# A change to a kernel

A Trainium2 kernel in Tile. Each change is traced through the code before it is run; then its result is given, and at the end why.

## The inputs

The reference program's inputs, by name, type and shape:

~~~text
L0_attn_x: float32 [2, 1024, 256]
L0_attn_Wq: float32 [256, 256]
L0_attn_bq: float32 [256]
L0_attn_Wk: float32 [256, 64]
L0_attn_bk: float32 [64]
L0_attn_Wv: float32 [256, 64]
L0_attn_bv: float32 [64]
L0_attn_Wo: float32 [256, 256]
L0_attn_bo: float32 [256]
L0_ffn_w_gate: int8 [256, 1024]
L0_ffn_w_up: int8 [256, 1024]
L0_ffn_w_down: int8 [1024, 256]
L0_ffn_s_gate: float32 [1024]
L0_ffn_s_up: float32 [1024]
L0_ffn_s_down: float32 [256]
L1_attn_Wq: float32 [256, 2048]
L1_attn_Wk: float32 [256, 2048]
L1_attn_Wv: float32 [256, 2048]
L1_attn_Wa: float32 [256, 16]
L1_attn_ba: float32 [16]
L1_attn_Wb: float32 [256, 16]
L1_attn_bb: float32 [16]
L1_attn_Wg: float32 [256, 2048]
L1_attn_Wo: float32 [2048, 256]
L1_attn_conv_q_w: float32 [2048, 1, 4]
L1_attn_conv_q_b: float32 [2048]
L1_attn_conv_k_w: float32 [2048, 1, 4]
L1_attn_conv_k_b: float32 [2048]
L1_attn_conv_v_w: float32 [2048, 1, 4]
L1_attn_conv_v_b: float32 [2048]
L1_attn_ln_w: float32 [128]
L1_attn_ln_b: float32 [128]
L1_ffn_up_weight: float32 [1024, 256]
L1_ffn_down_weight: float32 [256, 1024]
L1_ffn_up_scale: float32 [1024]
L1_ffn_down_scale: float32 [256]
L1_ffn_output_scale: float32 [1]
~~~

## The kernel

This version passes the check below. Parts that the changes do not touch are left out, as marked.

~~~python
from contextlib import ExitStack
from functools import partial
from itertools import chain
import numpy as np
import concourse.bass as bass
import concourse.tile as tile
from concourse import mybir
from concourse._compat import with_exitstack
F32 = mybir.dt.float32
F32R = mybir.dt.float32r
I8 = mybir.dt.int8
I32 = mybir.dt.int32
# ... lines 13 to 15 left out
PSUM = bass.MemoryType.PSUM
P = 128
B, T, E = 2, 1024, 256
NT = B * T // P
# ... lines 20 to 25 left out
H, DK, KS = 16, 128, 4
SCALE = DK ** -0.5
HP = 2
NS = H // HP
HT = 512
HC = HT // P
# ... lines 32 to 34 left out
U = HP * HC
EPS = 1e-5
NEG = -1e30
def constants():
    i, j = np.arange(P)[:, None], np.arange(P)[None, :]
    ident = (i == j).astype(np.float32)
    freqs = (np.float32(10000.0) ** (-(2.0 * np.arange(D // 2, dtype=np.float32)) / D)).astype(np.float32)
    theta = np.arange(1, T + 1, dtype=np.float32)[:, None] * freqs
    cos, sin = np.cos(theta).astype(np.float32), np.sin(theta).astype(np.float32)
    cosT = np.tile(np.concatenate([cos, cos], 1).T, (P // D, 1))
    sinT = np.tile(np.concatenate([-sin, sin], 1).T, (P // D, 1))
    causal = np.where(j <= i, 0.0, NEG).astype(np.float32)
    idl = np.broadcast_to(np.eye(SB, dtype=np.float32), (P, SB, SB))
    ib = np.tile(np.eye(BL, dtype=np.float32), (Q, 1))
    pat = np.zeros((P, G), np.float32)
    for g in range(G):
        pat[ROW * g + 3 * D : ROW * g + 3 * D + 2, g] = 1.0
    return {
# ... lines 53 to 55 left out
        "c_ident": ident,
        "c_rope": np.stack([cosT, sinT], axis=1),
        "c_mask": np.stack([ident, causal.T], axis=1),
    }
LEAD, SETTLE = 1.7, 0.28
SPLIT = 0.75
NEXT = 3
DELAY = 7
FSTEP = 3
GBUFS = 3
AHEAD = 4
# ... lines 67 to 75 stand in the diff
    def link(self, made):
        if self.strict and self.last is not None:
            self.tc.add_manual_dep(
                made.ins, self.last.ins.name,
                mybir.DependencyInfo(mybir.DependencyClass.NoSync, mybir.DependencyReason.DATA), reason="order",
            )
        self.last = made
        self.count += 1
        return made
def delta_rule(
    tc, a, w1d, xs, ident, load_tokens, store_tokens, mm3, sub_low, rsqrt, layernorm, open_pool, gx, gates, halves,
    before, out, up_scale, down_scale, te,
):
# ... lines 89 to 91 left out
    early = open_pool(left, "dearly", "left", 2)
    conv_pool = open_pool(left, "dconv", "left")
    x2 = open_pool(cols, "dx", "left", 2)
    pools = {}
    dram = left.enter_context(tc.tile_pool(name="ddram", bufs=2, space=bass.MemoryType.DRAM))
    ps_p = open_pool(left, "ps_p", "left", 2, PSUM)
    ps_m = open_pool(left, "ps_m", "left", 2, PSUM)
    def open_late():
        pools["late"] = open_pool(right, "dlate", "right", 2)
        pools["w"] = open_pool(outer, "dw", "right")
        for name, bufs in (("c", 2), ("t", 1), ("l", 1)):
            pools[name] = open_pool(right, "ps_" + name, "right", bufs, PSUM)
# ... lines 104 to 107 left out
    def half_tile(pool, tag, bufs):
        return pool.tile([P, HT], F32, name=tag, tag=tag, bufs=bufs)
    def bank(pool, tag, name):
        return pool.tile([P, HT], F32, name=name, tag=tag)
    def q4(t):
        return t.rearrange("p (c t) -> p c t", t=P)
    cw = load(a["conv_w"], [P, 3, H, KS], "cw")
    cb = load(a["conv_b"], [P, 3, H], "cb")
    lnw = load(a["ln_w"], [P, 1], "lnw")
    lnb = load(a["ln_b"], [P, 1], "lnb")
    nc.vector.tensor_scalar(lnw, lnw, -0.5, None, ALU.mult)
    nc.vector.tensor_scalar(lnb, lnb, 0.5, None, ALU.mult)
    X = cst.tile([3 * BL, 2 * U, 2 * BL], F32, name="X", tag="X")
    nc.gpsimd.memset(X, 0.0)
    lo = cst.tile([P, 2 * U, BL], F32, name="lo", tag="lo")
    dt = cst.tile([P, 2 * U, BL], F32, name="dt", tag="dt")
# ... lines 124 to 126 left out
    halos = cst.tile([P, 3, H, KS - 1], F32, name="halos", tag="halos")
    ends = cst.tile([P, 3, H, KS - 1], F32, name="ends", tag="ends")
    def decay(hi, hd, which, tag):
        t = half_tile(early if tag == "da" else pools["w"], tag, 2)
        nc.sync.dma_start(out=t, in_=halves[hi]["dec"][which, hd].partition_broadcast(P))
        return t
    def weights(m, s):
        w = []
        for part in range(2):
            pool, name = pools["w"] if m == "g" else x2, f"w{m}{part}"
            t = pool.tile([P, 2, HP * P], F32R, name=name, tag=name, bufs=2 if m == "k" else 1)
            nc.sync.dma_start(
                out=t.bitcast(F32),
                in_=w1d[m, part][:, s * HP * P : (s + 1) * HP * P].rearrange("(k p) f -> p k f", p=P),
            )
# ... lines 142 to 148 stand in the diff
    def project(m, i, h):
        hi, s = place(i)
        if h == 0 and ("w" + m) not in st[i]:
            st[i]["w" + m] = weights(m, s)
        wh, wl = st[i]["w" + m]
        xh, xl = halves[hi]["xh"], halves[hi]["xl"]
        pp = bank(ps_p, "p", "pp")
        hs = slice(h * P, (h + 1) * P)
        for k in range(2):
            mm3(pp, wh[:, k, hs], wl[:, k, hs], xh[:, k, :], xl[:, k, :], k == 0, k == 1)
        return pp
    def carry(n):
        nc.gpsimd.memset(ends[:, n], 0.0)
        for d in range(1, KS):
            part = early.tile([P, H, KS - 1], F32, name="part", tag="tmp")
            w = cw[:, n, :, KS - 1 - d : KS - d].to_broadcast([P, H, d])
            nc.gpsimd.tensor_mul(part[:, :, 0:d], halos[:, n, :, KS - 1 - d :], w)
            nc.gpsimd.tensor_add(ends[:, n, :, 0:d], ends[:, n, :, 0:d], part[:, :, 0:d])
    def conv(m, i, h, bufs, pp):
# ... lines 168 to 212 stand in the diff
                te.link(nc.tensor.matmul(pkk[:, t], lhsT=k[:, t], rhs=k[:, t], start=True, stop=True))
            nc.vector.scalar_tensor_tensor(
# ... lines 215 to 221 stand in the diff
        else:
            st[i]["d1"] = st[i - 1]["d1"]
        for q in range(Q):
            r = slice(q * BL, (q + 1) * BL)
            nc.sync.dma_start(
                out=st[i]["d1"][q, n * U : (n + 1) * U].rearrange("u j t -> j u t"), in_=lt[r, :, r]
            )
    def split_block(i):
        t = early.tile([P, 2 * SB * SB], F32, name="ll", tag="ll", bufs=1)
        b = lambda n: t[:, n * SB * SB : (n + 1) * SB * SB].rearrange("p (j t) -> p j t", t=SB)
        return b(0), b(1), t
    def blocks(i, psum):
        NB = Q * 2 * U
        ll, tt, dd = split_block(i)
        d1 = st[i]["d1"]
        for h in range(2):
            r = slice(h * SB, (h + 1) * SB)
            nc.sync.dma_start(
                out=ll[h * NB : (h + 1) * NB], in_=d1.rearrange("q u j t -> (q u) j t")[:, r, r]
            )
        nc.sync.dma_start(out=tt.rearrange("p c r -> p (c r)"), in_=a["c_idl"])
        for q in range(Q):
# ... lines 244 to 249 stand in the diff
            n, m = j + 1, SB - 1 - j
            tmp = early.tile([P, 64], F32, name="tmp", tag="tmp")
            tm = tmp[:, 0 : n * m].rearrange("p (c r) -> p c r", r=m)
            nc.vector.tensor_mul(
# ... lines 254 to 260 stand in the diff
            out=d2_.rearrange("h q u c r -> (h q u) (c r)"), in_=tt.rearrange("p c r -> p (c r)")
        )
        for q in range(Q):
            for h in range(2):
                o = q * BL + h * SB
                nc.sync.dma_start(
                    out=dt[o : o + SB, :, h * SB : (h + 1) * SB], in_=d2_[h, q].rearrange("u c r -> c u r")
                )
# ... lines 269 to 275 stand in the diff
        with tc.high_priority():
# ... lines 277 to 300 stand in the diff
        p1 = bank(*psum, "p1").rearrange("p (u t) -> p u t", t=BL)
        with tc.high_priority():
# ... lines 303 to 389 stand in the diff
        for c in chunks:
            for h in range(HP):
                n = (c - c1) * HP + h
                oc, r1 = o[:, c, h, :], rs[:, n : n + 1]
                how = (NORM if i < last else NORM_LAST)[n]
                if how == "A":
                    nc.scalar.activation(oc, oc, AF.Identity, bias=nb[:, n : n + 1], scale=r1)
# ... lines 397 to 405 stand in the diff
            y = half_tile(pools["late"], "y", 1)[:, 0 : nc_ * P]
            nc.scalar.activation(pt, pt, AF.Identity, bias=lnb, scale=lnw)
            nc.vector.scalar_tensor_tensor(y, st[i]["gt", h][:, t1], 1.0, pt, ALU.add, ALU.mult)
            yh = pools["late"].tile([P, HT], F32R, name="yh", tag="yh", bufs=2)[:, 0 : nc_ * P]
            yl = pools["late"].tile([P, HT], F32R, name="yl", tag="yl", bufs=2)[:, 0 : nc_ * P]
# ... lines 411 to 418 stand in the diff
                    t = slice((c0 + c) * P, (c0 + c + 1) * P)
                    yh, yl = ys[h]
                    mm3(pf[:, c, :], yh[:, t], yl[:, t], wo[0][:, h, :], wo[1][:, h, :], h == 0, h == HP - 1)
            xc = x[:, c1 + c0 : c1 + c0 + 2, :]
            nc.vector.tensor_add(xc, pf, xc)
# ... lines 424 to 448 stand in the diff
            for h in range(HP):
                r = slice(h * P, (h + 1) * P)
                te.link(nc.tensor.matmul(
                    pr[:, r], lhsT=st[i]["v", h][:, t], rhs=ident, start=True, stop=(M is None), is_transpose=True
                ))
# ... lines 454 to 468 stand in the diff
                keep = dict(tag="S", bufs=NS) if c == HC - 1 else dict(tag="M")
                Mn = pools["late"].tile([P, HP * P], F32, name="M", **keep)
                for h in range(HP):
                    r = slice(h * P, (h + 1) * P)
# ... lines 473 to 484 stand in the diff
                if M is not None:
                    te.link(nc.tensor.matmul(po[:, r], lhsT=st[i]["q", h][:, t], rhs=M[:, r], start=True, stop=False))
                te.link(nc.tensor.matmul(
                    po[:, r], lhsT=st[i]["at", h][:, t], rhs=wc[:, r], start=(M is None), stop=True
# ... lines 489 to 505 stand in the diff
        for n in range(4):
            k, c = n // 2, n % 2 * HT
# ... lines 508 to 529 stand in the diff
            if hi == ends:
                x = halves[hi]["x"]
            else:
                x = ring("x2l", [P, HC, E], F32, gx)
                nc.sync.dma_start(
                    out=x, in_=xs[hi * HT : (hi + 1) * HT, :].rearrange("(n p) e -> p n e", p=P)
                )
            for n in range(0, nc_, 2):
                if hi == ends:
                    while not halves[hi].get("done", 0) > c0 + n:
                        yield 0.5
                pt = bank(ps_p, "p", "pt").rearrange("p (k t) -> p k t", k=2)
                for k in range(2):
                    for i in range(2):
                        te.link(nc.tensor.transpose(
                            pt[:, k, i * P : (i + 1) * P], x[:, c0 + n + i, k * P : (k + 1) * P], ident
                        ))
                t = slice(n * P, (n + 2) * P)
                nc.scalar.copy(xh[:, :, t], pt)
                for k in range(2):
                    sub_low(nc.vector, xl[k][:, t], pt[:, k, :], xh[:, k, t])
                yield 0.5
            po = [bank(pools["l"], "l", "po")[:, w_], bank(ps_m, "m", "po")[:, w_]]
            for f in range(NF + 1):
                if f < NF:
                    ph = bank(ps_p, "p", "ph")[:, w_]
                    for k in range(2):
# ... lines 557 to 563 stand in the diff
                    yield 0.86 * nc_ / HC
                if f > 0:
                    g = f - 1
# ... lines 567 to 573 stand in the diff
            for d in range(2):
                nc.scalar.activation(ys[d][:, w_], po[d], AF.Copy, scale=down_scale[:, d : d + 1])
            for n in range(0, nc_, 2):
                pt = bank(ps_p, "p", "pt").rearrange("p (c e) -> p c e", e=E)
                for i in range(2):
                    for d in range(2):
                        t = slice((n + i) * P, (n + i + 1) * P)
                        te.link(nc.tensor.transpose(pt[:, i, d * P : (d + 1) * P], ys[d][:, t], ident))
                xc = x[:, c0 + n : c0 + n + 2, :]
                nc.vector.tensor_add(xc, pt, xc)
# ... lines 584 to 653 stand in the diff
def tile_two_layers(ctx: ExitStack, tc: tile.TileContext, a, out):
    nc = tc.nc
    te = InLine(tc)
    const = ctx.enter_context(tc.tile_pool(name="const", bufs=1))
    drams = ctx.enter_context(tc.tile_pool(name="drams", bufs=1, space=bass.MemoryType.DRAM))
    xs = drams.tile([B * T, E], F32, name="xs", tag="xs")
    def load(pool, src, shape, dtype=F32, name=None, eng=None):
        t = pool.tile(shape, dtype, name=name, tag=name)
        (eng or nc.sync).dma_start(out=t, in_=src)
# ... lines 663 to 669 left out
    ident = load(const, a["c_ident"], [P, P], name="ident")
    def load_tokens(pool, n, count, bufs=1, tag="xtok"):
        t = pool.tile([P, count, E], F32, name="xtok", tag=tag, bufs=bufs)
        nc.sync.dma_start(out=t, in_=xs[n * P : (n + count) * P, :].rearrange("(n p) e -> p n e", p=P))
        return t
    def store_tokens(dst, n, t):
        nc.sync.dma_start(out=dst[n * P : (n + t.shape[1]) * P, :].rearrange("(n p) e -> p n e", p=P), in_=t)
    def rsqrt(y, var, v, t, eps=EPS, eng=None):
        nc.vector.tensor_scalar(v, var, eps, None, ALU.add)
        nc.vector.tensor_scalar(t.bitcast(I32), v.bitcast(I32), 1, None, ALU.logical_shift_right)
        nc.vector.tensor_scalar(y.bitcast(I32), t.bitcast(I32), -1, 0x5F3759DF, ALU.mult, ALU.add)
        for _ in range(3):
            if eng is None:
                nc.vector.tensor_mul(t, y, y)
                nc.vector.scalar_tensor_tensor(t, t, -0.5, v, ALU.mult, ALU.mult)
                nc.vector.scalar_tensor_tensor(y, t, 1.5, y, ALU.add, ALU.mult)
            else:
                eng.tensor_mul(t, y, y)
                eng.tensor_mul(t, t, v)
                eng.tensor_scalar(t, t, -0.5, 1.5, ALU.mult, ALU.add)
                eng.tensor_mul(y, y, t)
    def layernorm(pool, x, t0, n, tag="ln"):
        m = pool.tile([P, n, 11], F32, name=tag, tag=tag)
        for i in range(n):
            nc.vector.bn_stats(m[:, i, 5:11], x[:, t0 + i, :])
            nc.vector.bn_aggr(m[:, i, 0:2], m[:, i, 5:11])
        rsqrt(m[:, :, 2], m[:, :, 1], m[:, :, 3], m[:, :, 4])
        for i in range(n):
            nc.vector.tensor_scalar(
                x[:, t0 + i, :], x[:, t0 + i, :], m[:, i, 0:1], m[:, i, 2:3], ALU.subtract, ALU.mult
            )
    def transpose_split(psum, tag, x, hi, lo, n, col):
        pt = psum.tile([P, 2, 2 * P], F32, name="pt", tag=tag)
        for k in range(2):
            for i in range(2):
                te.link(nc.tensor.transpose(pt[:, k, i * P : (i + 1) * P], x[:, n + i, k * P : (k + 1) * P], ident))
        nc.scalar.copy(hi[:, :, col : col + 2 * P], pt)
        sub_low(nc.vector, lo[:, :, col : col + 2 * P], pt, hi[:, :, col : col + 2 * P])
    def mm3(out, lhi, llo, rhi, rlo, k0=True, k1=True):
        te.link(nc.tensor.matmul(out, lhsT=lhi, rhs=rhi, start=k0, stop=False))
        te.link(nc.tensor.matmul(out, lhsT=lhi, rhs=rlo, start=False, stop=False))
        te.link(nc.tensor.matmul(out, lhsT=llo, rhs=rhi, start=False, stop=k1))
# ... lines 712 to 717 left out
    w1d = {}
    def split_weights(pool):
        for m in "kqvgo":
            for part in range(2):
                shape = [H * P, E] if m == "o" else [E, H * P]
                w1d[m, part] = drams.tile(shape, F32, name=f"w1{m}{part}", tag=f"w1{m}{part}")
# ... lines 724 to 746 left out
    def open_pool(group, name, side, bufs=1, space=bass.MemoryType.SB):
        return group.enter_context(tc.tile_pool(name=name, bufs=bufs, side=side, space=space))
    halves = [dict() for _ in range(2 * B)]
    def gates(hi, raw, psum):
# ... lines 751 to 754 left out
        ge = hv["ge"] = gx.tile([P, H, HC], F32, name="ge", tag="ge")
        dec = hv["dec"] = drams.tile([2, H, HT], F32, name=f"dec{hi}", tag=f"dec{hi}")
        bank = lambda name: psum[0].tile([P, HT], F32, name=name, tag=psum[1])
# ... lines 758 to 772 left out
        nc.scalar.activation(ab, pab, AF.Sigmoid, bias=bab)
# ... lines 774 to 787 left out
        dg = raw()[0:H, 0 : H * HC].rearrange("h (g c) -> h g c", c=HC)
# ... lines 789 to 793 left out
        te.link(nc.tensor.matmul(pe, lhsT=ones, rhs=dg.rearrange("h g c -> h (g c)"), start=True, stop=True))
# ... lines 795 to 878 left out
    def project(b, m, half, xs):
        xh, xl = xs
        c0, nr = m * P, (P, P, 64)[m]
        c = slice(half * 512, half * 512 + 512)
        tt = []
        pp = ps_s.tile([P, 2, 512], F32, name="pp", tag="s")
        for r in range(2):
            w0 = c0 + r * 320
            for k in range(2):
                n = P if r else nr
                mm3(pp[0:n, r, :], whi[:, k, w0 : w0 + n], wlo[:, k, w0 : w0 + n],
                    xh[:, k, :], xl[:, k, :], k == 0, k == 1)
            t = work.tile([P, 512], F32, name="t", tag="t", bufs=4)
            nc.vector.scalar_tensor_tensor(
                t[0:nr], pp[0:nr, r, :], bqk[0:nr, 2 * m + r : 2 * m + r + 1], rope[0:nr, r, c], ALU.add, ALU.mult
            )
            tt.append(t)
        if m == 2:
            if half == 0:
                pool, tag, bufs = (work2, "es", 4) if b == 0 else (work, "xf", 1)
                vts[b] = pool.tile([P, 2, 512], F32, name="vt", tag=tag, bufs=bufs)
            nc.scalar.activation(vts[b][:, half, :], pp[:, 1, :], AF.Identity, bias=bqk[:, 5:6])
        t = tt[0]
        eng = nc.vector if b == 0 and m != 1 else nc.gpsimd
        eng.tensor_add(t[0:nr], t[0:nr], tt[1][0:nr])
        hi = work.tile([P, 512], F32R, name="hi", tag="hi")
        lo = work.tile([P, 512], F32R, name="lo", tag="lo")
        nc.scalar.copy(hi[0:nr], t[0:nr])
        sub_low(eng, lo[0:nr], t[0:nr], hi[0:nr])
        hf, lf = hi.bitcast(F32), lo.bitcast(F32)
        if m < 2:
            for s, src in enumerate((hf, hf, lf)):
                nc.sync.dma_start(
                    out=qds[b][m][:, :, s * D : s * D + D, c].rearrange("k g r t -> (k g) r t"), in_=src
                )
        else:
            for s, src in enumerate((hf, lf, hf)):
                nc.sync.dma_start(out=kds[b][:, s * D : s * D + D, c], in_=src[0:64, :])
# ... lines 917 to 928 left out
        for c0 in range(0, T, T // nh):
# ... lines 930 to 1050 left out
    def layer_out(b, ih):
        for n in range(4 * ih, 4 * ih + 4):
            po = ps_e.tile([P, E], F32, name="po", tag="e")
            for k in range(2):
                te.link(nc.tensor.matmul(
                    po, lhsT=yTs[b, k][:, n * P : (n + 1) * P], rhs=wout["w"][:, k, :], start=(k == 0), stop=(k == 1)
# ... lines 1057 to 1060 left out
    def first_pass():
        for b in range(B):
# ... lines 1063 to 1069 left out
            for kv in range(HKV):
# ... lines 1071 to 1078 left out
                if b + 1 < B and kv >= NEXT:
# ... lines 1080 to 1082 left out
                    if n < 2:
                        if half == 0:
                            clear_rows(b + 1, n)
                        xs = xcols[b + 1][half]
# ... lines 1087 to 1095 left out
    def second_pass():
        late = []
# ... lines 1098 to 1114 left out
    def open_ffn(group):
        wfp = open_pool(group, "wffn", "right")
        tiles = []
# ... lines 1118 to 1130 left out
        def new(tag, shape, bufs, dtype=F32):
            return pool.tile(shape, dtype, name=tag, tag=tag, bufs=bufs)
        def block(n):
# ... lines 1134 to 1137 left out
            hs = []
            po = [ps_o.tile([P, E], F32, name="po", tag="o") for _ in range(2)]
            for f in range(NF + 2):
                if f < NF:
# ... lines 1142 to 1150 left out
                    h, hh, hl = (
# ... lines 1152 to 1182 left out
        def run(blocks):
            for n in blocks:
                yield from block(n)
        gpool = open_pool(gate_group, "graw", "right", GBUFS)
        def gate0():
            return gates(0, lambda t=F32: gpool.tile([P, HT], t, name="graw", tag="graw"), (ps_h, "h"))
# ... lines 1189 to 1222 left out
    for _ in part0:
# ... lines 1224 to 1226 left out
    def rest():
        yield from ffn0(range(TB, NT, 2))
        ffn_group.close()
        l0.close()
# ... lines 1231 to 1293 left out
~~~

## The check

Each version is built for the chip and then run in the instruction-level simulator with its race detector on. The run must end, and the outputs must be finite and agree with the reference within bounds. A version can fail by a data race, a semaphore race, a deadlock, NaN or inf, wrong values, a read of memory that it has not written, or a refusal by the build. The simulator fills memory that was never written with NaN and refuses most reads of bytes that still belong to an earlier tile. Tile gives a tile its slot at its first write; tiles of one tag take their slots in the order in which the code first writes them, while other ready work may be reordered; a deadlock over slots is found when the kernel is built.

## Change 1, to the kernel above

~~~diff
--- before.py
+++ after.py
@@ -67,9 +67,38 @@
 START = 29
 RAW = 4
 NORM, NORM_LAST = 'PDAPDAPD', 'DDADADAA'
-KEYS, OTHERS, FIRST_OTHERS, RECUR, RESTS, GATES, LEVELS, TAIL = 4.8, 10.8, 15.2, 9.6, 4.4, 3.1, 24.2, 1.7
-FFN0, FFN1, FFN1_LAST, FFN1_TAIL = 15.0, 2.0, 8.0, 1.0
-LEVEL_STEPS = 7.0, 1.5, 1.5, 3.0, 1.7, 2.7, 0.509, 2.908
+UNIT, GAP = 120, 10
+AT_ROWS, AT_QUERIES, AT_KC, AT_GATE, AT_SCORES = 1, 31, (42, 52), 61, (71, 81)
+AT_KEYS, AT_DECAY, AT_TRIANGLE = 91, 113, (131, 141, 146)
+AT_BLOCKS, BLOCK_STEP = (44, 52), 3.5
+AT_LEVELS = 43, 53, 73, 83, 103, 113, 132, 142
+AT_FFN = 24
+AT_FINISH, AT_FINISH_LAST, AT_HALF = (41, 51, 101, 111), (31, 41, 71, 76), ((22, 30, 46), (12, 18, 36))
+FFN0, FFN1, FFN1_LAST, FFN1_TAIL = 7.6, 22.0, 27.0, 40.0
+class Places:
+    def __init__(self, te):
+        self.te, self.streams, self.count, self.held = te, [], 0, 0
+    def add(self, gen, at, base=None, share=None, chain=False):
+        self.count += 1
+        self.streams.append([at, self.count, gen, at if base is None else base, share, chain])
+    def run(self, end, idle=()):
+        while True:
+            due = sorted(p for p in self.streams if p[0] < end)
+            if not due:
+                return
+            p = due[0]
+            if p[5] and self.te.count < self.held + 4:
+                p = next((o for o in due if o[4]), p)
+            before = self.te.count
+            w = next(p[2], None)
+            if w is None:
+                self.streams.remove(p)
+            elif p[4]:
+                p[0] += w * UNIT / p[4]
+            else:
+                p[0] = max(p[0], p[3] + w)
+            if p[5] and self.te.count > before:
+                self.held = self.te.count
 class InLine:
     def __init__(self, tc):
         self.tc, self.strict, self.last, self.count = tc, False, None, 0
@@ -142,7 +171,7 @@
             w.append(t)
         return w
     st = [dict() for _ in range(B * 2 * NS)]
-    tails, state = [], [None] * NS
+    state, lines = [None] * NS, Places(te)
     last = B * 2 * NS - 1
     def place(i):
         return divmod(i, NS)
@@ -168,45 +197,48 @@
         hi, s = place(i)
         n, hd = "qkv".index(m), s * HP + h
         acc = half_tile(early if m == "k" else conv_pool, m, bufs)
-        nc.scalar.activation(
-            acc, pp, AF.Identity, bias=cb[:, n, hd : hd + 1], scale=cw[:, n, hd, KS - 1 : KS]
-        )
-        if hi % 2 == 0:
-            nc.scalar.copy(halos[:, n, hd, :], pp[:, HT - KS + 1 :])
-        for d in range(1, KS):
-            nc.vector.scalar_tensor_tensor(
-                acc[:, d:], pp[:, 0 : HT - d], cw[:, n, hd, KS - 1 - d : KS - d], acc[:, d:], ALU.mult, ALU.add
-            )
+        with tc.high_priority():
+            nc.scalar.activation(
+                acc, pp, AF.Identity, bias=cb[:, n, hd : hd + 1], scale=cw[:, n, hd, KS - 1 : KS]
+            )
+            if hi % 2 == 0:
+                nc.scalar.copy(halos[:, n, hd, :], pp[:, HT - KS + 1 :])
+            for d in range(1, KS):
+                nc.vector.scalar_tensor_tensor(
+                    acc[:, d:], pp[:, 0 : HT - d], cw[:, n, hd, KS - 1 - d : KS - d], acc[:, d:], ALU.mult, ALU.add
+                )
         if hi % 2:
             if s == 0 and h == 0:
                 carry(n)
             nc.vector.tensor_add(acc[:, 0 : KS - 1], acc[:, 0 : KS - 1], ends[:, n, hd, :])
         nc.scalar.activation(acc, acc, AF.Silu)
         st[i][m, h] = acc
-    def keys(i):
+    def keys(i, t0):
         hi, s = place(i)
         col = halves[hi]["col"]
-        lt = early.tile([P, U, P], F32, name="lt", tag="lt", bufs=5)
-        st[i]["lt"] = lt
-        nc.gpsimd.memset(lt[:, :, 0:1], 0.0)
-        dec = [decay(hi, s * HP + h, 0, "da") for h in range(HP)]
         pps = [project("k", i, h) for h in range(HP)]
         if i < last:
             st[i + 1]["wk"] = weights("k", place(i + 1)[1])
         for h in range(HP):
             conv("k", i, h, 10, pps[h])
-        yield 1.3 * HP
+        yield t0 + AT_DECAY - AT_KEYS
+        lt = early.tile([P, U, P], F32, name="lt", tag="lt", bufs=5)
+        st[i]["lt"] = lt
+        nc.gpsimd.memset(lt[:, :, 0:1], 0.0)
         for h in range(HP):
             hd = s * HP + h
+            dec = decay(hi, hd, 0, "da")
             d1 = early.tile([P, HC, P], F32, name="d1", tag="raw", bufs=RAW)
             nc.gpsimd.affine_select(
                 d1, col[:, :, hd].unsqueeze(2).to_broadcast([P, HC, P]),
                 pattern=[[0, HC], [1, P]], compare_op=ALU.is_equal, fill=0.0, base=0, channel_multiplier=-1,
             )
             e = half_tile(early, "at", 10)
-            nc.vector.tensor_tensor_scan(e, dec[h], d1.rearrange("p c t -> p (c t)"), 0.0, ALU.mult, ALU.add)
+            nc.vector.tensor_tensor_scan(e, dec, d1.rearrange("p c t -> p (c t)"), 0.0, ALU.mult, ALU.add)
             st[i]["at", h] = e
-            k = st[i]["k", h]
+        for h in range(HP):
+            yield t0 + AT_TRIANGLE[h] - AT_KEYS
+            e, k = st[i]["at", h], st[i]["k", h]
             pkk = bank(ps_m, "m", "pkk")
             for c in range(HC):
                 t = slice(c * P, (c + 1) * P)
@@ -215,7 +247,7 @@
                 lt[:, h * HC : (h + 1) * HC, 1:P], q4(pkk)[:, :, 1:P], SCALE, q4(e)[:, :, 0 : P - 1],
                 ALU.mult, ALU.mult,
             )
-            yield 1.1
+        yield t0 + AT_TRIANGLE[2] - AT_KEYS
         n = i % 2
         if n == 0:
             st[i]["d1"] = dram.tile([Q, 2 * U, BL, BL], F32, name="d1_", tag="d1_")
@@ -244,6 +276,7 @@
             nc.sync.dma_start(
                 out=lo[q * BL : q * BL + SB, :, SB:BL], in_=d1[q, :, 0:SB, SB:BL].rearrange("u j t -> j u t")
             )
+        yield AT_BLOCKS[1]
         wide = bank(*psum, "pi")[:, 0 : SB * SB].rearrange("p (c r) -> p c r", r=SB)
         nc.scalar.copy(wide, tt)
         for j in range(SB - 1):
@@ -254,7 +287,7 @@
                 tm, wide[:, 0:n, j : j + 1].to_broadcast([P, n, m]), ll[:, j : j + 1, j + 1 : SB].to_broadcast([P, n, m])
             )
             nc.vector.tensor_sub(wide[:, 0:n, j + 1 : SB], wide[:, 0:n, j + 1 : SB], tm)
-            yield 0.3
+            yield AT_BLOCKS[1] + BLOCK_STEP * (j + 1)
         nc.scalar.copy(tt, wide)
         d2_ = dram.tile([2, Q, 2 * U, SB, SB], F32, name="d2_", tag="d2_")
         nc.sync.dma_start(
@@ -269,7 +302,6 @@
         nc.vector.transpose(dd, dt.rearrange("p u t -> p (u t)"))
         st[i]["dd"] = dd.rearrange("p (u t) -> p u t", t=BL)
     def levels(i, psum):
-        yield LEVEL_STEPS[0]
         dd = st[i]["dd"]
         quarter = [slice(q * BL, (q + 1) * BL) for q in range(Q)]
         p0 = bank(*psum, "p0").rearrange("p (u t) -> p u t", t=BL)
@@ -277,24 +309,23 @@
             for v in range(2 * U):
                 for r in quarter:
                     te.link(nc.tensor.matmul(p0[r, v, :], lhsT=lo[r, v, :], rhs=dd[r, v, :], start=True, stop=True))
-        yield LEVEL_STEPS[1]
         n0 = early.tile([P, 2 * U, BL], F32, name="n0", tag="tt", bufs=1)
         nc.vector.scalar_tensor_tensor(
             n0, p0, -1.0, ib.unsqueeze(1).to_broadcast([P, 2 * U, BL]), ALU.mult, ALU.add
         )
+        yield AT_LEVELS[1]
         px = bank(*psum, "px").rearrange("p (u t) -> p u t", t=BL)
         with tc.high_priority():
             for v in range(2 * U):
                 for r in quarter:
                     te.link(nc.tensor.matmul(px[r, v, :], lhsT=dt[r, v, :], rhs=n0[r, v, :], start=True, stop=True))
-        yield LEVEL_STEPS[2]
         nc.scalar.copy(X[0 : 3 * BL, :, 0:BL], px[0 : 3 * BL])
         nc.scalar.copy(X[quarter[1], :, BL : 2 * BL], px[quarter[1]])
         nc.vector.transpose(dd.rearrange("p u t -> p (u t)"), px.rearrange("p u t -> p (u t)"))
         for n in range(2):
             for r in quarter:
                 nc.scalar.copy(st[i + n]["lt"][r, :, r], dd[r, n * U : (n + 1) * U])
-        yield LEVEL_STEPS[3]
+        yield AT_LEVELS[2]
         b0, b1, b2, b3 = [slice(q * BL, (q + 1) * BL) for q in range(Q)]
         A, Z = slice(0, 64), slice(64, 128)
         us = [(n * U + u, st[i + n]["lt"], u) for n in range(2) for u in range(U)]
@@ -303,87 +334,109 @@
             for v, lt, u in us:
                 te.link(nc.tensor.matmul(p1[b1, v, :], lhsT=lt[b0, u, b1], rhs=X[b0, v, 0:BL], start=True, stop=True))
                 te.link(nc.tensor.matmul(p1[b3, v, :], lhsT=lt[b2, u, b3], rhs=X[b2, v, 0:BL], start=True, stop=True))
-        yield LEVEL_STEPS[4]
         n1 = early.tile([P, 2 * U, BL], F32, name="n1", tag="tt", bufs=1)
         for r in (b1, b3):
             nc.scalar.activation(n1[r], p1[r], AF.Copy, scale=-1.0)
+        yield AT_LEVELS[3]
         p2 = bank(*psum, "p2").rearrange("p (u t) -> p u t", t=BL)
         with tc.high_priority():
             for v, lt, u in us:
                 te.link(nc.tensor.matmul(p2[b0, v, :], lhsT=n1[b1, v, :], rhs=lt[b1, u, b1], start=True, stop=True))
                 te.link(nc.tensor.matmul(p2[b1, v, :], lhsT=lt[b1, u, b1], rhs=n1[b1, v, :], start=True, stop=True))
                 te.link(nc.tensor.matmul(p2[b2, v, :], lhsT=n1[b3, v, :], rhs=lt[b3, u, b3], start=True, stop=True))
-        yield LEVEL_STEPS[5]
         nc.vector.tensor_copy(X[b1, :, 0:BL], p2[b1])
         for n in range(2):
             lt = st[i + n]["lt"]
             nc.scalar.copy(lt[b0, :, b1], p2[b0, n * U : (n + 1) * U])
             nc.scalar.copy(lt[b2, :, b3], p2[b2, n * U : (n + 1) * U])
         for n in range(2):
+            yield AT_LEVELS[4 + 2 * n]
             p3 = bank(*psum, "p3").rearrange("p (u t) -> p u t", t=64)
             with tc.high_priority():
                 for v, lt, u in us[n * U : (n + 1) * U]:
                     te.link(nc.tensor.matmul(p3[Z, u, :], lhsT=lt[A, u, Z], rhs=X[A, v, :], start=True, stop=True))
-            yield LEVEL_STEPS[6]
             n3 = early.tile([P, U, 64], F32, name="n3", tag="n3", bufs=1)
             nc.scalar.activation(n3[Z], p3[Z], AF.Copy, scale=-1.0)
+            yield AT_LEVELS[5 + 2 * n]
             p4 = bank(*psum, "p4").rearrange("p (u t) -> p u t", t=64)
             with tc.high_priority():
                 for v, lt, u in us[n * U : (n + 1) * U]:
                     te.link(nc.tensor.matmul(p4[A, u, :], lhsT=n3[Z, u, :], rhs=lt[Z, u, Z], start=True, stop=True))
             nc.scalar.copy(st[i + n]["lt"][A, :, Z], p4[A])
-            yield LEVEL_STEPS[7]
-    def others(i):
-        for m in "qv":
-            pps = [project(m, i, h) for h in range(HP)]
-            for h in range(HP):
-                conv(m, i, h, 4, pps[h])
-            yield 1.3 * HP
+    def pair(m, i):
+        pps = [project(m, i, h) for h in range(HP)]
         for h in range(HP):
-            e, k, q = st[i]["at", h], st[i]["k", h], st[i]["q", h]
-            pk = bank(ps_m, "m", "pk")
-            for c in range(HC):
-                t = slice(c * P, (c + 1) * P)
-                te.link(nc.tensor.transpose(pk[:, t], k[:, t], ident))
-            kc = conv_pool.tile([P, HC, P], F32, name="kc", tag="kc", bufs=4)
-            nc.vector.scalar_tensor_tensor(
-                kc, q4(pk), -SCALE, q4(e)[:, :, P - 1 : P].to_broadcast([P, HC, P]), ALU.mult, ALU.mult
-            )
-            st[i]["kc", h] = kc
-            pkq = bank(ps_m, "m", "pkq")
-            for c in range(HC):
-                t = slice(c * P, (c + 1) * P)
-                te.link(nc.tensor.matmul(pkq[:, t], lhsT=k[:, t], rhs=q[:, t], start=True, stop=True))
-            nc.vector.scalar_tensor_tensor(e, pkq, -SCALE, e, ALU.mult, ALU.mult)
-            yield 1.3
-    def rest_of(i):
+            conv(m, i, h, 4, pps[h])
+    def key_rows(i, h):
+        k, e = st[i]["k", h], st[i]["at", h]
+        pk = bank(ps_m, "m", "pk")
+        for c in range(HC):
+            t = slice(c * P, (c + 1) * P)
+            te.link(nc.tensor.transpose(pk[:, t], k[:, t], ident))
+        kc = conv_pool.tile([P, HC, P], F32, name="kc", tag="kc", bufs=4)
+        nc.vector.scalar_tensor_tensor(
+            kc, q4(pk), -SCALE, q4(e)[:, :, P - 1 : P].to_broadcast([P, HC, P]), ALU.mult, ALU.mult
+        )
+        st[i]["kc", h] = kc
+    def scores(i, h):
+        e, k, q = st[i]["at", h], st[i]["k", h], st[i]["q", h]
+        pkq = bank(ps_m, "m", "pkq")
+        for c in range(HC):
+            t = slice(c * P, (c + 1) * P)
+            te.link(nc.tensor.matmul(pkq[:, t], lhsT=k[:, t], rhs=q[:, t], start=True, stop=True))
+        nc.vector.scalar_tensor_tensor(e, pkq, -SCALE, e, ALU.mult, ALU.mult)
+    def decays(i):
         hi, s = place(i)
-        dec = [decay(hi, s * HP + h, 1, "dg") for h in range(HP)]
-        for h in range(HP):
-            q, k = st[i]["q", h], st[i]["k", h]
-            gs = dec[h]
-            nc.gpsimd.tensor_mul(q, q, gs)
-            nc.gpsimd.tensor_mul(q4(k)[:, :, 1:P], q4(k)[:, :, 1:P], q4(gs)[:, :, 0 : P - 1])
-            yield 0.2
+        st[i]["dg"] = [decay(hi, s * HP + h, 1, "dg") for h in range(HP)]
+    def decayed(i, h):
+        q, k, gs = st[i]["q", h], st[i]["k", h], st[i]["dg"][h]
+        nc.gpsimd.tensor_mul(q4(k)[:, :, 1:P], q4(k)[:, :, 1:P], q4(gs)[:, :, 0 : P - 1])
+        nc.gpsimd.tensor_mul(q, q, gs)
+    def gate(i):
         pps = [project("g", i, h) for h in range(HP)]
         for h in range(HP):
             g = half_tile(pools["late"], "gt", 5)
             nc.scalar.activation(g, pps[h], AF.Tanh, scale=0.5)
             st[i]["gt", h] = g
-        yield 1.3 * HP
-    def finish(i, wo, o, chunks):
+    def others(i):
+        pair("v", i)
+        yield AT_QUERIES
+        pair("q", i)
+        for h in range(HP):
+            yield AT_KC[h]
+            key_rows(i, h)
+        if i > 0:
+            yield AT_GATE
+            decays(i)
+            gate(i)
+        for h in range(HP):
+            yield AT_SCORES[h]
+            scores(i, h)
+            if i > 0:
+                decayed(i, h)
+    def rest_of_first():
+        decays(0)
+        for h in range(HP):
+            decayed(0, h)
+        yield AT_GATE
+        gate(0)
+    def finish(i, o, m, chunks, places):
         hi, s = place(i)
         if s == 0:
             halves[hi]["x"] = load_tokens(pools["late"], hi * HC, HC)
         x = halves[hi]["x"]
+        if chunks[0] == 0:
+            st[i]["wo"] = []
+            for part in range(2):
+                t = pools["late"].tile([P, HP, E], F32R, name=f"wo{part}", tag=f"wo{part}", bufs=1)
+                nc.sync.dma_start(
+                    out=t.bitcast(F32),
+                    in_=w1d["o", part][s * HP * P : (s + 1) * HP * P, :].rearrange("(h p) e -> p h e", p=P),
+                )
+                st[i]["wo"].append(t)
+        wo = st[i]["wo"]
         c1, nc_ = chunks[0], len(chunks)
         t1 = slice(c1 * P, (c1 + nc_) * P)
-        m = pools["late"].tile([P, HC * HP, 6], F32, name="om", tag="om")[:, 0 : nc_ * HP, :]
-        for c in chunks:
-            for h in range(HP):
-                st6 = pools["late"].tile([P, 6], F32, name="ost", tag="ost")
-                nc.vector.bn_stats(st6, o[:, c, h, :])
-                nc.vector.bn_aggr(m[:, (c - c1) * HP + h, 0:2], st6)
         rs, nb = m[:, :, 2], m[:, :, 3]
         rsqrt(rs, m[:, :, 1], m[:, :, 4], m[:, :, 5], EPS * SCALE * SCALE, nc.gpsimd if i < last else None)
         nc.vector.scalar_tensor_tensor(nb, m[:, :, 0], -1.0, rs, ALU.mult, ALU.mult)
@@ -397,9 +450,9 @@
                 else:
                     eng = nc.gpsimd if how == "P" else nc.vector
                     eng.tensor_scalar(oc, oc, m[:, n, 0:1], r1, ALU.subtract, ALU.mult)
-        yield 0
         ys = []
         for h in range(HP):
+            yield places[h]
             pt = bank(pools["t"], "t", "pt")[:, 0 : nc_ * P]
             for c in chunks:
                 te.link(nc.tensor.transpose(pt[:, (c - c1) * P : (c - c1 + 1) * P], o[:, c, h, :], ident))
@@ -411,8 +464,8 @@
             (nc.gpsimd.tensor_copy if i < last else nc.scalar.copy)(yh, y)
             sub_low(nc.gpsimd if i < last else nc.vector, yl, y, yh)
             ys.append((yh, yl))
-            yield 0.45 * nc_ / HC
         for c0 in range(0, nc_, 2):
+            yield places[2 + c0 // 2]
             pf = bank(pools["t"], "t", "pf").rearrange("p (c e) -> p c e", e=E)
             for c in range(2):
                 for h in range(HP):
@@ -424,25 +477,28 @@
             if s == NS - 1:
                 layernorm(gx, x, c1 + c0, 2)
                 halves[hi]["done"] = c1 + c0 + 2
-            yield 1.74
-        if s == NS - 1:
-            if hi < 2 * B - 1:
-                store_tokens(xs, hi * HC, x)
-            yield 0
+        if s == NS - 1 and hi < 2 * B - 1:
+            store_tokens(xs, hi * HC, x)
     def recur(i):
         hi, s = place(i)
         ge = halves[hi]["ge"]
         M = state[s] if hi % 2 else None
-        wo = []
-        for part in range(2):
-            t = pools["late"].tile([P, HP, E], F32R, name=f"wo{part}", tag=f"wo{part}", bufs=1)
-            nc.sync.dma_start(
-                out=t.bitcast(F32),
-                in_=w1d["o", part][s * HP * P : (s + 1) * HP * P, :].rearrange("(h p) e -> p h e", p=P),
-            )
-            wo.append(t)
         lt = st[i]["lt"]
         o = pools["late"].tile([P, HC, HP, P], F32, name="o", tag="o")
+        m = pools["late"].tile([P, HC * HP, 6], F32, name="om", tag="om")
+        def moments(c):
+            for h in range(HP):
+                st6 = pools["late"].tile([P, 6], F32, name="ost", tag="ost")
+                nc.vector.bn_stats(st6, o[:, c, h, :])
+                nc.vector.bn_aggr(m[:, c * HP + h, 0:2], st6)
+            part = HC // 2 if i == last else HC
+            if c % part == part - 1:
+                chunks = range(c + 1 - part, c + 1)
+                at = i * UNIT + 3 * GAP * (c + 1) + 3
+                lines.add(finish(
+                    i, o, m[:, chunks[0] * HP : (c + 1) * HP, :], chunks,
+                    AT_HALF[c // part] if i == last else AT_FINISH_LAST if i == last - 1 else AT_FINISH,
+                ), at, at if i == last else (i + 1) * UNIT)
         for c in range(HC):
             t = slice(c * P, (c + 1) * P)
             pr = bank(pools["c"], "c", "pr")
@@ -454,15 +510,20 @@
                 if M is not None:
                     te.link(nc.tensor.matmul(pr[:, r], lhsT=st[i]["k", h][:, t], rhs=M[:, r], start=False, stop=True))
             prs = pools["late"].tile([P, HP * P], F32, name="prs", tag="prs")
-            nc.scalar.copy(prs, pr[:, 0 : HP * P])
-            yield 0.9
+            with tc.high_priority():
+                nc.scalar.copy(prs, pr[:, 0 : HP * P])
+            if c:
+                yield 3 * GAP * c + 2
+                moments(c - 1)
+            yield 3 * GAP * c + GAP
             pw = bank(pools["c"], "c", "pw")
             for h in range(HP):
                 r = slice(h * P, (h + 1) * P)
                 te.link(nc.tensor.matmul(pw[:, r], lhsT=lt[:, h * HC + c, :], rhs=prs[:, r], start=True, stop=True))
             wc = pools["late"].tile([P, HP * P], F32, name="wc", tag="wc")
-            nc.scalar.copy(wc, pw[:, 0 : HP * P])
-            yield 0.9
+            with tc.high_priority():
+                nc.scalar.copy(wc, pw[:, 0 : HP * P])
+            yield 3 * GAP * c + 2 * GAP
             Mn = None
             if hi % 2 == 0 or c < HC - 1:
                 pm = bank(pools["c"], "c", "pm")
@@ -473,12 +534,13 @@
                     te.link(nc.tensor.matmul(pm[:, r], lhsT=st[i]["kc", h][:, c, :], rhs=wc[:, r], start=True, stop=True))
                 for h in range(HP):
                     r = slice(h * P, (h + 1) * P)
-                    if M is None:
-                        nc.vector.tensor_copy(Mn[:, r], pm[:, r])
-                    else:
-                        nc.vector.scalar_tensor_tensor(
-                            Mn[:, r], M[:, r], ge[:, s * HP + h, c : c + 1], pm[:, r], ALU.mult, ALU.add
-                        )
+                    with tc.high_priority():
+                        if M is None:
+                            nc.vector.tensor_copy(Mn[:, r], pm[:, r])
+                        else:
+                            nc.vector.scalar_tensor_tensor(
+                                Mn[:, r], M[:, r], ge[:, s * HP + h, c : c + 1], pm[:, r], ALU.mult, ALU.add
+                            )
             po = bank(pools["c"], "c", "po")
             for h in range(HP):
                 r = slice(h * P, (h + 1) * P)
@@ -489,17 +551,14 @@
                 ))
             nc.scalar.copy(o[:, c, :, :].rearrange("p h t -> p (h t)"), po[:, 0 : HP * P])
             M = Mn
-            if i == last and c in (HC // 2 - 1, HC - 1):
-                tails.append(finish(i, wo, o, range(c + 1 - HC // 2, c + 1)))
-            yield 0.6
+            yield 3 * GAP * (c + 1) + (2 if c == HC - 1 else 0)
         state[s] = M
-        if i < last:
-            tails.append(finish(i, wo, o, range(HC)))
+        moments(HC - 1)
     def raws(dtype=F32):
         return early.tile([P, KS - 1 + HT], dtype, name="raw", tag="raw", bufs=RAW)[:, 0:HT]
     def last_ffn():
         def ring(tag, shape, dtype=F32R, pool=early):
-            bufs = {"k": 10, "at": 10, "lt": 5, "ll": 1, "tt": 1, "wq0": 1, "wq1": 1, "wv0": 1, "wv1": 1}.get(tag, 2)
+            bufs = {"k": 10, "at": 10, "lt": 5}.get(tag, 2)
             return pool.tile(shape, dtype, name="s" + tag, tag=tag, bufs=bufs)
         up = [ring("k", [P, HT]) for _ in range(4)]
         dn = [ring("at", [P, 2, E]) for _ in range(4)]
@@ -508,22 +567,25 @@
             raw = raws()
             nc.sync.dma_start(out=raw, in_=a["up"][k * P : (k + 1) * P, c : c + HT])
             nc.scalar.activation(up[n], raw, AF.Sign)
-            yield 0
             raw = raws().rearrange("p (k e) -> p k e", e=E)
             nc.sync.dma_start(
                 out=raw, in_=a["dn"][2 * n * P : (2 * n + 2) * P, :].rearrange("(k p) e -> p k e", p=P)
             )
             nc.scalar.activation(dn[n], raw, AF.Sign)
-            yield 0
-        parts = [ring("lt", [P, 2, HT]) for _ in range(3)]
-        hs = [ring(tag, [P, HT], F32) for tag in ("ll", "tt")]
-        places = []
-        for tags in (("wk0", "wk0", "wk1", "wk1"), ("wq0", "wq1", "wv0", "wv1")):
-            t = [ring(tag, [P, HT], F32R if n < 2 else F32, x2) for n, tag in enumerate(tags)]
-            places.append((t[:2], t[2:]))
+        yield 0
+        parts = [[t[:, n] for n in range(2)] for t in (ring("lt", [P, 2, HT]) for _ in range(2))]
+        parts.append([raws(F32R) for _ in range(2)])
+        hs = [ring("da", [P, HT], F32) for _ in range(2)]
+        places = [(
+            [ring("wk0", [P, HT], F32R, x2) for _ in range(2)], [ring("wk1", [P, HT], F32, x2) for _ in range(2)]
+        )]
         ends = 2 * B - 1
         pieces = [(hi, 0, HC) for hi in range(ends)] + [(ends, c, HC // 2) for c in range(0, HC, HC // 2)]
         for j, (hi, c0, nc_) in enumerate(pieces):
+            if j == 1:
+                places.append((
+                    [ring("k", [P, HT]) for _ in range(2)], [ring("at", [P, HT], F32) for _ in range(2)]
+                ))
             xl, ys = places[j % 2]
             xh = ring("x2h", [P, 2, HT], F32R, gx)
             w_ = slice(0, nc_ * P)
@@ -557,7 +619,7 @@
                         w = up[2 * k + f // 4][:, f % 4 * P : (f % 4 + 1) * P]
                         te.link(nc.tensor.matmul(ph, lhsT=w, rhs=xh[:, k, w_], start=(k == 0), stop=False))
                         te.link(nc.tensor.matmul(ph, lhsT=w, rhs=xl[k][:, w_], start=False, stop=(k == 1)))
-                    h, (hh, hl) = hs[f % 2][:, w_], [parts[f % 3][:, i, w_] for i in range(2)]
+                    h, (hh, hl) = hs[f % 2][:, w_], [parts[f % 3][i][:, w_] for i in range(2)]
                     nc.scalar.activation(h, ph, AF.Relu, scale=up_scale[:, f : f + 1])
                     nc.vector.tensor_copy(hh, h)
                     sub_low(nc.vector if f % 2 == 0 else nc.gpsimd, hl, h, hh)
@@ -567,7 +629,7 @@
                     for d in range(2):
                         for i in range(2):
                             te.link(nc.tensor.matmul(
-                                po[d], lhsT=dn[g // 2][:, g % 2, d * P : (d + 1) * P], rhs=parts[g % 3][:, i, w_],
+                                po[d], lhsT=dn[g // 2][:, g % 2, d * P : (d + 1) * P], rhs=parts[g % 3][i][:, w_],
                                 start=(g == 0 and i == 0), stop=(g == NF - 1 and i == 1),
                             ))
                     yield 0.86 * nc_ / HC
@@ -584,70 +646,53 @@
                 layernorm(gx, x, c0 + n, 2, "lf")
                 store_tokens(out, hi * HC + c0 + n, xc)
                 yield 0.5
-    def rest():
-        while tails:
-            w = next(tails[0], None)
-            if w is None:
-                tails.pop(0)
-            else:
-                yield w
-    def merge(parts, aside=None, chain=None):
-        parts = [[g, w, 0.0, True] for g, w in parts]
-        if aside:
-            parts.append([*aside, 0.0, False])
-        held = None
-        if chain:
-            chain = [*chain, 0.0, True]
-            parts.append(chain)
-        while any(p[3] for p in parts):
-            free = [p for p in parts if not (p is chain and held is not None and te.count < held + 4)]
-            p = min(free or parts, key=lambda p: p[2] / p[1])
-            w = next(p[0], None)
-            if w is None:
-                parts.remove(p)
-            else:
-                p[2] += w
-            if p is chain:
-                held = te.count
     def drain(g):
         for _ in g:
             pass
     for i in range(-AHEAD, last + 1):
         te.strict = i >= 0
+        t = i * UNIT
         if i == -2:
             drain(blocks(0, (ps_m, "m")))
             drain(before)
         if i == -1:
-            merge([(keys(3), KEYS)])
+            drain(keys(3, 0))
             drain(levels(0, (ps_m, "m")))
             open_late()
-        n = i + AHEAD - 1
-        parts = []
-        if n % 2 == 1 and 3 <= n <= last:
-            drain(blocks(n - 1, (pools["l"], "l")))
-        if n % 2 == 0 and 4 <= n <= last + 1:
-            parts.append((levels(n - 2, (pools["l"], "l")), LEVELS))
-        if i != -1 and i + AHEAD <= last:
-            parts.append((keys(i + AHEAD), KEYS))
+        if i < -1:
+            lines.add(keys(i + AHEAD, 0), t)
+        elif i >= 0 and i + AHEAD <= last:
+            lines.add(keys(i + AHEAD, AT_KEYS), t + AT_KEYS, t)
         if i == -2:
-            parts.append((others(0), FIRST_OTHERS))
-        elif 0 <= i + 1 <= last:
-            parts.append((rest_of(0) if i == -1 else chain(others(i + 1), rest_of(i + 1)), OTHERS))
-        if i >= 0 and tails:
-            parts.append((rest(), RESTS))
+            lines.add(others(0), t)
+        elif i == -1:
+            lines.add(rest_of_first(), t)
+        elif 0 <= i < last:
+            lines.add(others(i + 1), t + AT_ROWS, t)
+        if i >= 0:
+            lines.add(recur(i), t, chain=True)
+            if i % 2 == 0 and i + 2 <= last:
+                lines.add(blocks(i + 2, (pools["l"], "l")), t + AT_BLOCKS[0], t)
+            if i % 2 == 1 and i + 1 <= last:
+                lines.add(levels(i + 1, (pools["l"], "l")), t + AT_LEVELS[0], t)
         hi, s = place(i + AHEAD + 1)
         if s == 0 and 0 < hi < 2 * B:
-            parts.append((gates(hi, raws, (ps_m, "m")), GATES))
+            lines.add(gates(hi, raws, (ps_m, "m")), t, share=3.1)
+        if i == -AHEAD:
+            lines.add(before, t, share=FFN0)
         if i == START:
             ffn1 = last_ffn()
-        aside = None
-        if i < -1:
-            aside = before, FFN0
-        elif i >= START:
-            aside = ffn1, FFN1_LAST if i == last else FFN1
-        merge(parts, aside, (recur(i), RECUR) if i >= 0 else None)
-    merge([(rest(), TAIL)], (ffn1, FFN1_TAIL))
-    drain(ffn1)
+            next(ffn1)
+        if i == START + 1:
+            lines.add(ffn1, t + AT_FFN, share=FFN1)
+        for p in lines.streams:
+            if i == last and p[4] == FFN1:
+                p[4] = FFN1_LAST
+        lines.run(t + UNIT)
+    for p in lines.streams:
+        if p[4]:
+            p[4] = FFN1_TAIL
+    lines.run(np.inf)
     for g in (outer, right, cols, left):
         g.close()
 @with_exitstack
~~~

### Trace

1. The hunks in order.
- Constants: weights become places on a time line (`UNIT` 120, `GAP` 10). New class `Places`.
- `tails` goes and `lines` comes.
- `conv` gains high priority. `keys` allocates `lt`, `da`, `raw`, `at` later and yields places.
- `blocks` and `levels` yield places (tags `l`, `ll`, `tt`, `n3`; consts `lo`, `dt`, `X`).
- `others`/`rest_of` become `pair`, `key_rows`, `scores`, `decays`, `decayed`, `gate`.
- `finish` loads `wo` and receives `m`. `recur` owns `om`, calls `moments`, and adds `finish` to `lines`.
- `last_ffn`: rings move to `k`, `at`, `lt`, `raw`, `da`, `wk0`, `wk1`.
- The driver loop uses `lines.run`.

2. Does `Places.run` keep order and end? It takes the smallest `[at, count, ...]`; `count` is unique, so generators are never compared. A place yield sets `max(p[0], base + w)`; a share yield adds `w*120/share`. `finish` streams added inside a step enter the next `sorted`. A stream past `end` stays for the next iteration, so each old "finished by the end of the merge" must now come from numbers.

3. Prelude. i=-4: `keys(0, 0)` at -480, yields 113-91=22, then 40, 50, 55: ends -425. i=-3: `keys(1, 0)` ends -305. i=-2: `blocks(0)` drains with both triangles present. `drain(before)` exhausts a generator still in `streams`; its next step returns None and it is removed. `others(0)` runs -240 to -159; `keys(2)` ends -185. i=-1: `keys(3, 0)` and `levels(0)` drain, and `open_late` precedes `rest_of_first`, which needs `pools["w"]` and `pools["late"]`. Names exist when read.

4. Middle trip, blocks and levels. `blocks(4)` starts at 240+44=284. It needs `keys(4)`, ended 146, and `keys(5)`, ended 120+146=266. Its bank `l` (one slot) is held from 292 to 240+104.5=344.5. `levels(4)` starts 360+43=403; `levels(2)` ended 120+142=262. So the single `l` slot alternates. `X` is last read by `levels(2)` at 252 and rewritten after 403. `dd`, inside `ll`, is last read at 173, before `ll` is taken again at 284.

5. Does `recur(2)` read a half-built `lt`? Its first `pw` is at 240+10. `levels(2)` copies `lt` of 2 at 120+113=233 and `lt` of 3 at 262, before 360. The inverse is traced before its reader; this closes by nine units.

6. Slots in steady state.
- `k`, 10 slots, two a unit: `keys(i+4)` at 91 takes the slots of i-1, whose `pr` read is at place 90 of the previous unit. `at` is last read by `po` at place 110 there; `lt` (5) is last read at place 100.
- `v`, `q`, `kc` (4): unit i reuses i-2, whose recurrence is over.
- `gt` (5): unit i writes at (i-1)*120+61 and in rotation needs tile 2i-4, which is `gt` of (i-2, 0), read by `finish(i-2)` at (i-1)*120+41. Closed.
- `o`, `om` (2): unit i writes from i*120+20; `finish(i-2)` ended at (i-1)*120+111.

7. Arithmetic order within a unit. `key_rows` reads raw `k` and `e`'s last column at 42 and 52; `scores` overwrites `e` at 71 and 81, and `decayed` scales `k` and `q` after each `scores`. `keys` used raw `e` and `k` units before. For unit 0, `scores` end at -159 and `decayed` comes at -120. The values agree with the old order.

8. `finish`. Statistics now go to `m` in `recur`; `finish` starts at i*120+123, after the last `moments` at 122. The slice `chunks[0]*HP : (c+1)*HP` gives 8 rows, or 4 for a last-unit half, matching `n = (c - c1) * HP + h`. `places[2 + c0 // 2]` reaches index 3 for four chunks and 2 for a half; the tuples have 4 and 3 entries.

9. Does the last `wo` deadlock? `finish(31)` opens at 3720+63 and its DMA takes the one-slot `wo`, while `finish(30)` reads the old tile in `pf` at 3720+71 and 76. The DMA waits for the release; those matmuls need only `ys(30)`, made at 31 and 41, and nothing before them in PE order needs the new `wo`. The new `pf` is at 63+46=109. A wait, not a cycle. `yh`/`yl` (2) are retaken at 85, after 76.

10. `last_ffn` slots. `next(ffn1)` at i=29 takes 4 `k` and 4 `at`; live are units 29 to 31, 6 of each, so 10 in all. `recur(28)` has only `moments` left. At j==1, two more `k` are taken near 3710 and two more `at` later, after `recur(29)` ended at 3602. `parts` takes two `lt` beside units 30 and 31, four of five. The two held `raw` tiles come after `keys(31)`, ended 28*120+26. `hs` in `da` and `wk0`/`wk1` (2 each) have no later user. `[P, 2, HT]` is 1024 elements, as is `[P, U, P]`; the widths of the others match too.

11. Can ffn1's `po` take bank `l` before `levels(30)` is done? `levels(30)` writes last at 3480+142=3622; ffn1 is placed at 3624. The chain hold may pull a share stream early, so the counts are needed. 3593: 8 matmuls of `levels`. 3600: `recur(30)` free. 3601: `pair("v")` adds 12. 3610: free. 3612: `levels` adds 8. 3620: free. So no pull occurs before 3622, and `po` is first written only at f=1.

12. Can the wait on `done` spin for ever? A held chain with ffn1 issuing no PE work could. Through unit 31, ffn1 receives about 17.6+27=44.6 units. With NF read as 8 from the four `up` tiles, three full pieces cost about 47, so it still issues matmuls when `recur(31)` makes its last step at 3842. Afterwards only place streams feed `done`, and sorting reaches them. Closed.

13. `gates` now has a share of 3.1 from i=3, 11, 19 and is not forced to end before `keys(8)` at 4*120+91. Its yields are left out; the old weight was the same 3.1. A total near that ends around 480, before 571. The unseen lines are not guessed at.

14. High priority in `conv` and `recur` moves ready work only; data dependencies and first-write order remain. PSUM keeps 2+2+2+1+1=8 banks, and no tag or operand kind is new.

15. Forecast. The riskiest new access is ffn1's `po` in the one-slot bank `l`, closed by `lines.add(ffn1, t + AT_FFN, share=FFN1)`, 24 against 22. Next is the early `wo` load, closed by its release. The residue is the unseen `gates`. A pass is expected.

Verdict before the run: it passes the check (chance of passing: 77 in 100).

### Result

The version passed the check. It also gave the right result on a Trainium2 chip.

## Why change 1 passed

A near version deadlocked:

~~~text
DeadlockException: Deadlock detected!
Tile wo0_26321 (needed by I-26322, InstDMACopy from kernel.py::432) is waiting for a slot of tag 'wo0' (without tag= or offset=, a tile's tag is its name) of pool 'dlate' (bufs=1); all of that tag's slots are held by wo0_26064.
Tile wo1_26323 (needed by I-26324, InstDMACopy from kernel.py::432) is waiting for a slot of tag 'wo1' (without tag= or offset=, a tile's tag is its name) of pool 'dlate' (bufs=1); all of that tag's slots are held by wo1_26066.
[cut]
~~~

From that version to this one:

~~~diff
--- before.py
+++ after.py
@@ -74,5 +74,5 @@
 AT_LEVELS = 43, 53, 73, 83, 103, 113, 132, 142
 AT_FFN = 24
-AT_FINISH, AT_HALF = (41, 51, 101, 111), (10, 20, 40, 40)
+AT_FINISH, AT_FINISH_LAST, AT_HALF = (41, 51, 101, 111), (31, 41, 71, 76), ((22, 30, 46), (12, 18, 36))
 FFN0, FFN1, FFN1_LAST, FFN1_TAIL = 7.6, 22.0, 27.0, 40.0
 class Places:
@@ -497,5 +497,6 @@
                 at = i * UNIT + 3 * GAP * (c + 1) + 3
                 lines.add(finish(
-                    i, o, m[:, chunks[0] * HP : (c + 1) * HP, :], chunks, AT_HALF if i == last else AT_FINISH
+                    i, o, m[:, chunks[0] * HP : (c + 1) * HP, :], chunks,
+                    AT_HALF[c // part] if i == last else AT_FINISH_LAST if i == last - 1 else AT_FINISH,
                 ), at, at if i == last else (i + 1) * UNIT)
         for c in range(HC):
~~~

`wo0` and `wo1` have one slot each, and `finish` now loads them itself. `finish(31)` opens its first half at 31*120 + 63 = 3783. That load waits until `finish(30)` has read the old pair in its last `pf` matmuls.

In the near version unit 30 still used `AT_FINISH`, so its `pf` stood at 3821 and 3831. The first half of unit 31, with 40 as its third place, wrote its `pf` at 3823. `te.link` orders the PE by code: the 3823 matmuls need the new `wo`, the new `wo` needs the old one released, and the release needs the 3831 matmuls queued behind. The message names both tags and their holders. That the holders are unit 30's tiles is likely, from this schedule. `yh` and `yl` (two slots) would likely wait too, since unit 31 would take them at 3793 and 3803.

`AT_FINISH_LAST` moves unit 30's `pf` to 3791 and 3796, and `AT_HALF` puts unit 31's first at 3829 and its first `yh` at 3805. Every old reader now precedes every PE user of the new tiles. The rule comes from the message and the code: a one-slot tile is released by its last reader, which must not stand behind a user of the new tile in the fixed PE order.

The trace in hindsight. Step 9 decided it: it asks about the one-slot `wo`, and 71 and 76 against 109, and 76 against 85, recount correctly.

Step 5 is right that the inverse precedes its reader, but its margin is false: "this closes by nine units". `lt` of unit 2 is finished at 233 and first read by `pw` at 250, 17 units; unit 3's gap is 262 to 370.

Step 13 rests on left-out `gates` yields. Step 12 infers NF as 8, which `up[2 * k + f // 4]` with four tiles supports; its 44.6 stands to within a step, since `run` takes only streams with `p[0] < end`, so the chain hold moves `ffn1`'s steps earlier within a unit and adds none. The pass settles both for this schedule. Step 15 ranks `po` in bank `l` above the `wo` load, while the near version broke at `wo`.

To carry over. When a change re-times generators that share a one-slot tag and a fixed PE order, check at the first and last units, where the spacing changes, that every read of the old tile is written before the first PE instruction that needs the new one.
